# TensorE convolution loop rolled into a runtime loop over image groups, with a single patch buffer refilled in two parts and per-lot semaphores

A Trainium2 kernel in raw Bass, reviewed for correctness before it was run.

## The reference

~~~python
import numpy as np
import jax
import jax.numpy as jnp
def _softmax(x, axis=-1):
    return jax.nn.softmax(x, axis=axis)
def _gelu(x):
    return jax.nn.gelu(x, approximate=True)
def _silu(x):
    return jax.nn.silu(x)
def _sigmoid(x):
    return jax.nn.sigmoid(x)
def _layernorm(x, axis=-1, eps=1e-05):
    m = jnp.mean(x, axis=axis, keepdims=True)
    v = jnp.var(x, axis=axis, keepdims=True)
    return (x - m) / jnp.sqrt(v + eps)
def _scatter_add(tgt, idx, src, axis=0):
    return tgt.at[idx].add(src)
def _segment_sum(src, seg, n):
    return jax.ops.segment_sum(src, seg, n)
kernel_name = 'mk_conv_preact_d1_conv_nchw64_r2_faa51e'
def setup_inputs(seed: int=0):
    np.random.seed(seed)
    _w = jnp.asarray
    def _rec_inputs():
        import jax
        import jax.numpy as jnp
        _gk = jax.random.key(seed)
        x = 7.22e-05 + 1 * jax.random.normal(jax.random.fold_in(_gk, 1), (32, 32, 32, 32), jnp.float32)
        return x
    x = _rec_inputs()
    def _L0_conv_setup():
        import jax, jax.numpy as jnp
        import numpy as np
        PS = 8
        E = 8
        def patchify(x, ps):
            B, C, h, w = x.shape
            nv, nh = (h // ps, w // ps)
            xp = jnp.pad(x, ((0, 0), (0, 0), (1, 1), (1, 1)))
            k = ps + 2
            iv = jnp.arange(nv)[:, None] * ps + jnp.arange(k)[None, :]
            ih = jnp.arange(nh)[:, None] * ps + jnp.arange(k)[None, :]
            win = xp[:, :, iv[:, None, :, None], ih[None, :, None, :]]
            return win.reshape(B * nv * nh, C, k, k)
        def unpatchify(y, h, w, ps):
            y = y[:, :, 1:-1, 1:-1]
            nv, nh = (h // ps, w // ps)
            C = y.shape[1]
            p = y.reshape(-1, C, nv * nh, ps * ps)
            B = p.shape[0]
            p = p.transpose(0, 1, 3, 2)
            p = p.reshape(B, C, ps, ps, nv, nh)
            p = p.transpose(0, 1, 4, 2, 5, 3)
            return p.reshape(B, C, h, w)
        key = jax.random.key(seed)
        k1, k2, k3 = jax.random.split(key, 3)
        C = 32
        x = jax.random.normal(k1, (32, C, 32, 32), dtype=jnp.float32)
        Wg = jax.random.normal(k2, (C, E), dtype=jnp.float32) * 0.05
        bg = jnp.zeros((E,), dtype=jnp.float32)
        Wexp = jax.random.normal(k3, (E, C, C, 3, 3), dtype=jnp.float32) * 0.05
        bexp = jnp.zeros((E, C), dtype=jnp.float32)
        return {'x': x, 'Wg': Wg, 'bg': bg, 'Wexp': Wexp, 'bexp': bexp}
    _L0_conv_all = _L0_conv_setup()
    _L0_conv_in = {k: v for k, v in _L0_conv_all.items() if k in ('Wg', 'bg', 'Wexp', 'bexp')}
    del _L0_conv_all
    return {'x': x, 'L0_conv_Wg': _L0_conv_in['Wg'], 'L0_conv_bg': _L0_conv_in['bg'], 'L0_conv_Wexp': _L0_conv_in['Wexp'], 'L0_conv_bexp': _L0_conv_in['bexp']}
def reference(x, L0_conv_Wg, L0_conv_bg, L0_conv_Wexp, L0_conv_bexp):
    import jax
    import jax.numpy as jnp
    def _L0_conv_ref(x, Wg, bg, Wexp, bexp):
        import jax, jax.numpy as jnp
        import numpy as np
        PS = 8
        E = 8
        def patchify(x, ps):
            B, C, h, w = x.shape
            nv, nh = (h // ps, w // ps)
            xp = jnp.pad(x, ((0, 0), (0, 0), (1, 1), (1, 1)))
            k = ps + 2
            iv = jnp.arange(nv)[:, None] * ps + jnp.arange(k)[None, :]
            ih = jnp.arange(nh)[:, None] * ps + jnp.arange(k)[None, :]
            win = xp[:, :, iv[:, None, :, None], ih[None, :, None, :]]
            return win.reshape(B * nv * nh, C, k, k)
        def unpatchify(y, h, w, ps):
            y = y[:, :, 1:-1, 1:-1]
            nv, nh = (h // ps, w // ps)
            C = y.shape[1]
            p = y.reshape(-1, C, nv * nh, ps * ps)
            B = p.shape[0]
            p = p.transpose(0, 1, 3, 2)
            p = p.reshape(B, C, ps, ps, nv, nh)
            p = p.transpose(0, 1, 4, 2, 5, 3)
            return p.reshape(B, C, h, w)
        B, C, H, W = x.shape
        v_pad = PS - H % PS
        h_pad = PS - W % PS
        x = jnp.pad(x, ((0, 0), (0, 0), (0, v_pad), (0, h_pad)))
        h, w = (x.shape[2], x.shape[3])
        patched = patchify(x, PS)
        feat = patched.mean(axis=(2, 3))
        logits = feat @ Wg + bg
        probs = jax.nn.softmax(logits, axis=-1)
        routing = jax.nn.one_hot(jnp.argmax(logits, axis=-1), E, dtype=probs.dtype) * probs
        def expert(w_, b_):
            y = jax.lax.conv_general_dilated(patched, w_, (1, 1), 'SAME', dimension_numbers=('NCHW', 'OIHW', 'NCHW'))
            return jax.nn.relu(y + b_[None, :, None, None])
        outs = jax.vmap(expert)(Wexp, bexp)
        combined = jnp.einsum('ne,encij->ncij', routing, outs)
        y = unpatchify(combined, h, w, PS)
        return y[:, :, :H, :W]
    def _gn(v, G=32, eps=1e-05):
        B_, C_, H_, W_ = v.shape
        g = v.reshape(B_, G, C_ // G, H_, W_)
        m = jnp.mean(g, axis=(2, 3, 4), keepdims=True)
        s = jnp.var(g, axis=(2, 3, 4), keepdims=True)
        return ((g - m) / jnp.sqrt(s + eps)).reshape(v.shape)
    def _ln_c(v, eps=1e-06):
        m = jnp.mean(v, axis=1, keepdims=True)
        s = jnp.var(v, axis=1, keepdims=True)
        return (v - m) / jnp.sqrt(s + eps)
    def _ln_t(v, eps=1e-05):
        m = jnp.mean(v, axis=-1, keepdims=True)
        s = jnp.var(v, axis=-1, keepdims=True)
        return (v - m) / jnp.sqrt(s + eps)
    def _to_tokens(v):
        B_, C_, H_, W_ = v.shape
        return v.reshape(B_, C_, H_ * W_).transpose(0, 2, 1)
    def _from_tokens(t, like):
        B_, C_, H_, W_ = like.shape
        return t.transpose(0, 2, 1).reshape(B_, C_, H_, W_)
    x = x + _L0_conv_ref(_gn(x), L0_conv_Wg, L0_conv_bg, L0_conv_Wexp, L0_conv_bexp)
    return x
_drawn_inputs = setup_inputs
def setup_inputs(seed=0):
    import zlib
    import numpy as np
    out = dict(_drawn_inputs(seed))
    spreads = {'L0_conv_bg': (0.0, 0.1), 'L0_conv_bexp': (0.0, 0.8)}
    factors = {}
    for name, (base, spread) in spreads.items():
        noise = np.random.default_rng([zlib.crc32(name.encode()), seed]).standard_normal(out[name].shape)
        drawn = base * np.exp(spread * noise) if base else spread * noise
        out[name] = jnp.asarray(drawn.astype(out[name].dtype))
    for name, factor in factors.items():
        out[name] = (out[name] * factor).astype(out[name].dtype)
    return out
~~~

## The kernel before

This version passed the check below.

~~~python
from contextlib import ExitStack
import concourse.bass as bass
from concourse import mybir
B, C, H, W = 32, 32, 32, 32
E, TAPS, PS = 8, 3, 8
NB = 5
NP = NB * NB
KEEP = H // PS
GI, GROUPS = 4, B // 4
GN = GI * NP
PIX = PS * PS
WIN = PS + 2
PITCH = NB * PS + 2
ROWS = TAPS + 1
KP = ROWS * C
NW = TAPS * C
PAIR = 2 * NW
LOT, LOTS = NB, NP // NB
NCB = 6
XB = 5
SQ = 32
HALF = H * W // 2
SEG = 2
PATCH = PS * WIN
KEPT = GN * PATCH
ACT_LAYS, DVE_LAYS = (0, 1, 2, 3), (4, 5, 6, 7)
PAIRS = LOT * GI // 2
ACT_PAIRS = 5
POOL_PAIRS = PAIRS - ACT_PAIRS
POOL_AT = 32
INDICES = POOL_AT + LOTS * POOL_PAIRS
RING = 5
SPREAD = KEEP * KEEP
C_OWN, C_CODE, C_SPAN, C_HOME, C_PAIR, C_END = 0, 256, 264, 296, 496, 556
def build(nc, x, wgs, bg, wtab, ones, consts, out):
    fp32, i32 = mybir.dt.float32, mybir.dt.int32
    ALU, ACT, AX = mybir.AluOpType, mybir.ActivationFunctionType, mybir.AxisListType
    with ExitStack() as ctx:
        def sb(name, shape, dt=fp32):
            return ctx.enter_context(nc.sbuf_tensor(name, shape, dt))
        def bank(name):
            return ctx.enter_context(nc.psum_tensor(name, [128, 512], fp32))
        def sem(name):
            return ctx.enter_context(nc.semaphore(name))
        XG = [sb(f"XG{u}", [KP, GN, PATCH]) for u in range(2)]
        WS = sb("WS", [KP, RING, PAIRS, PAIR])
        WP = sb("WP", [KP, E * E * PAIR])
        XT = [sb(f"XT{i}", [128, H * W]) for i in range(XB)]
        XN = sb("XN", [128, PITCH * PITCH])
        ROWSUM = sb("ROWSUM", [128, NB * PITCH])
        WIND = sb("WIND", [128, NP * WIN * WIN])
        YT = sb("YT", [128, 2, NP * C])
        BLK = sb("BLK", [128, H * W])
        WT = BLK[0:KP, 0:E * NW]
        CONST = sb("CONST", [128, C_END])
        WGS = sb("WGS", [128, SEG * E, NP])
        PROD = sb("PROD", [128, SEG * E, NP])
        GATE = sb("GATE", [128, SEG * E])
        BG = sb("BG", [128, E])
        STATS = sb("STATS", [128, 12])
        MV = sb("MV", [128, 2])
        VAR, NEGMR, LN, ROOT, RSTD, NEWT = (sb(n, [128, 1]) for n in ("VAR", "NEGMR", "LN", "ROOT", "RSTD", "NEWT"))
        SUMS = sb("SUMS", [128, NP])
        LOGIT, LMINUS, LEXP, LCODE = (sb(n, [128, E]) for n in ("LOGIT", "LMINUS", "LEXP", "LCODE"))
        LMAX, LSUM, LPICK, PROB = (sb(n, [128, 1]) for n in ("LMAX", "LSUM", "LPICK", "PROB"))
        IDX = [sb(f"IDX{u}", [1, INDICES], i32) for u in range(2)]
        PTWO = [sb(f"PTWO{u}", [128, 2]) for u in range(2)]
        PBM = [sb(f"PBM{i}", [128, SPREAD]) for i in range(3)]
        PARTS = sb("PARTS", [128, SEG * SPREAD])
        conv_bank = [bank(f"conv_bank{i}") for i in range(NCB)]
        logit_bank, pick_bank = bank("logit_bank"), bank("pick_bank")
        windows_dram = [nc.dram_tensor(f"windows{u}", (GI * C * NP, WIN * WIN), fp32).ap() for u in range(2)]
        x_loaded = [sem(f"x_loaded{i}") for i in range(XB)]
        table_loaded, small_loaded, ones_loaded = sem("table_loaded"), sem("small_loaded"), sem("ones_loaded")
        pads_set, pairs_laid = sem("pads_set"), sem("pairs_laid")
        chain, pool_chain = sem("chain"), sem("pool_chain")
        var_ready, ln_done, root_ready, rstd_ready = sem("var_ready"), sem("ln_done"), sem("root_ready"), sem("rstd_ready")
        normalised = sem("normalised")
        windows_ready, windows_written = sem("windows_ready"), sem("windows_written")
        sums_ready, gate_ready, logits_done = sem("sums_ready"), sem("gate_ready"), sem("logits_done")
        below_max, exp_done = sem("below_max"), sem("exp_done")
        pick_ready, pick_done, index_ready = sem("pick_ready"), sem("pick_done"), sem("index_ready")
        own_ready, spread_ready = sem("own_ready"), sem("spread_ready")
        act_copied, pool_copied = sem("act_copied"), sem("pool_copied")
        taps_loaded = [sem(f"taps_loaded{u}") for u in range(2)]
        conv_done, lot_turned = sem("conv_done"), sem("lot_turned")
        out_ready, out_stored = sem("out_ready"), sem("out_stored")
        x_rows = x.rearrange("(g b) c h w -> g (b c) (h w)", b=GI)
        out_rows = out.rearrange("(g b) c h w -> g (b c) (h w)", b=GI)
        def pick_rows(engine, g, at, count):
            return nc.values_load_multi_w_load_instructions(
                IDX[g % 2][0:1, at:at + count], [engine.engine], min_val=0, max_val=(E * E - 1) * PAIR,
                skip_runtime_bounds_check_because="VectorE holds the index between 0 and the table's last pair")[1]
        def lay_even(e):
            return (bass.AP(WP, e * E * PAIR, [[E * E * PAIR, KP], [PAIR, E], [1, NW]]),
                    bass.AP(BLK, e * NW, [[H * W, KP], [0, E], [1, NW]]))
        def lay_odd(e):
            return (bass.AP(WP, e * PAIR + NW, [[E * E * PAIR, KP], [E * PAIR, E], [1, NW]]),
                    bass.AP(BLK, e * NW, [[H * W, KP], [0, E], [1, NW]]))
        block = ctx.enter_context(nc.Block())
        @block.sync
        def _(sp):
            def load_x(g):
                sp.dma_start(XT[g % XB][:], x_rows[g]).then_inc(x_loaded[g % XB], 16)
            def write_windows(g):
                sp.wait_ge(windows_ready, g + 1)
                if g > 1:
                    sp.wait_ge(taps_loaded[g % 2], 16 * TAPS * (g // 2))
                sp.dma_start(windows_dram[g % 2].rearrange("(p k) w -> p (k w)", k=NP), WIND[:]
                             ).then_inc(windows_written, 16)
            def read_patches(g):
                u = g % 2
                sp.wait_ge(windows_written, 16 * (g + 1))
                if g > 1:
                    sp.wait_ge(conv_done, LOTS * (g - 1))
                for ky in range(TAPS):
                    rows = bass.AP(XG[u], ky * KEPT, [[ROWS * KEPT, C], [PATCH, GN], [1, PATCH]])
                    sp.dma_start(rows, windows_dram[u].rearrange("(n j) w -> j n w", j=C)
                                 [:, :, ky * WIN:ky * WIN + PATCH]).then_inc(taps_loaded[u], 16)
            def stores(g):
                for q in range(2):
                    sp.wait_ge(out_ready, g * 2 + q + 1)
                    sp.dma_start(out_rows[g][:, q * HALF:(q + 1) * HALF],
                                 XT[g % XB][:, q * HALF:(q + 1) * HALF]).then_inc(out_stored, 16)
            load_x(0)
            load_x(1)
            load_x(2)
            load_x(3)
            write_windows(0)
            read_patches(0)
            write_windows(1)
            for g in range(GROUPS):
                if g > 0 and g + 3 < GROUPS:
                    if g + 3 >= XB:
                        sp.wait_ge(out_stored, 32 * (g + 3 - XB + 1))
                    load_x(g + 3)
                if g + 1 < GROUPS:
                    read_patches(g + 1)
                if g + 2 < GROUPS:
                    write_windows(g + 2)
                if g > 0:
                    stores(g - 1)
            stores(GROUPS - 1)
            sp.wait_ge(out_stored, 32 * GROUPS)
        @block.gpsimd
        def _(pool):
            def copies(g, lot):
                at = g * LOTS + lot
                index = pick_rows(pool, g, POOL_AT + lot * POOL_PAIRS, POOL_PAIRS)
                if at >= RING:
                    pool.wait_ge(conv_done, at - RING + 1)
                for i in range(POOL_PAIRS):
                    last = nc.gpsimd.tensor_copy(WS[:, at % RING, ACT_PAIRS + i, :],
                                                 WP[:, bass.ds(index[i], PAIR)])
                last.then_inc(pool_copied, 1)
            def spread(g):
                pool.wait_ge(own_ready, g + 1)
                if g > 0:
                    pool.wait_ge(spread_ready, g)
                if g > 2:
                    pool.wait_ge(out_ready, 2 * (g - 2))
                span = [CONST[:, C_SPAN + SPREAD * i:C_SPAN + SPREAD * (i + 1)] for i in range(2)]
                nc.gpsimd.tensor_scalar(PARTS[:, 0:SPREAD], span[0], PTWO[g % 2][:, 0:1], None, ALU.mult)
                nc.gpsimd.tensor_scalar(PARTS[:, SPREAD:], span[1], PTWO[g % 2][:, 1:2], None, ALU.mult
                                        ).then_inc(pool_chain, 1)
                pool.wait_ge(pool_chain, g + 1)
                nc.gpsimd.tensor_tensor(PBM[g % 3][:], PARTS[:, 0:SPREAD], PARTS[:, SPREAD:], ALU.add
                                        ).then_inc(spread_ready, 1)
            pool.wait_ge(table_loaded, 16)
            for e in range(E):
                last = nc.gpsimd.tensor_copy(*lay_even(e))
            last.then_inc(pairs_laid, 1)
            pool.wait_ge(pairs_laid, 3)
            for g in range(GROUPS):
                pool.wait_ge(index_ready, g + 1)
                for lot in range(LOTS):
                    copies(g, lot)
                    if lot == 1:
                        spread(g)
        @block.vector
        def _(dve):
            steps = [0]
            def then_next(ins):
                steps[0] += 1
                ins.then_inc(chain, 1)
                dve.wait_ge(chain, steps[0])
            def statistics(g):
                dve.wait_ge(x_loaded[g % XB], 16 * (g // XB + 1))
                for h in range(2):
                    last = nc.vector.bn_stats(STATS[:, 6 * h:6 * h + 6], XT[g % XB][:, HALF * h:HALF * (h + 1)])
                then_next(last)
                then_next(nc.vector.bn_aggr(MV[:], STATS[:]))
                nc.vector.tensor_scalar(VAR[:], MV[:, 1:2], 1e-5, None, ALU.add).then_inc(var_ready, 1)
            def deviation(g):
                dve.wait_ge(root_ready, g + 1)
                then_next(nc.vector.tensor_scalar(NEWT[:], ROOT[:], ROOT[:], VAR[:], ALU.mult, ALU.mult))
                then_next(nc.vector.tensor_scalar(NEWT[:], NEWT[:], -0.5, 1.5, ALU.mult, ALU.add))
                if g > 0:
                    dve.wait_ge(normalised, g)
                then_next(nc.vector.tensor_scalar(RSTD[:], ROOT[:], NEWT[:], None, ALU.mult))
                nc.vector.tensor_scalar(NEGMR[:], MV[:, 0:1], RSTD[:], -1.0, ALU.mult, ALU.mult).then_inc(rstd_ready, 1)
            def gate(g):
                dve.wait_ge(normalised, g + 1)
                nc.vector.tensor_reduce(
                    bass.AP(ROWSUM, 0, [[NB * PITCH, 128], [NB, H + 2], [1, KEEP]]),
                    bass.AP(XN, 0, [[PITCH * PITCH, 128], [PITCH, H + 2], [PS, KEEP], [1, WIN]]), AX.X, ALU.add)
                then_next(nc.vector.tensor_copy(bass.AP(ROWSUM, KEEP, [[NB * PITCH, 128], [NB, H + 2]]),
                                                bass.AP(XN, W, [[PITCH * PITCH, 128], [PITCH, H + 2]])))
                nc.vector.tensor_reduce(
                    SUMS[:].rearrange("p (v h) -> p v h", v=NB),
                    bass.AP(ROWSUM, 0, [[NB * PITCH, 128], [PS * NB, NB], [1, NB], [NB, WIN]]),
                    AX.X, ALU.add).then_inc(sums_ready, 1)
                dve.wait_ge(sums_ready, g + 1)
                if g > 0:
                    dve.wait_ge(logits_done, g)
                then_next(nc.vector.tensor_tensor(PROD[:], WGS[:],
                                                  bass.AP(SUMS, 0, [[NP, 128], [0, SEG * E], [1, NP]]), ALU.mult))
                nc.vector.tensor_reduce(GATE[:], PROD[:], AX.X, ALU.add).then_inc(gate_ready, 1)
            def routing(g):
                dve.wait_ge(logits_done, g + 1)
                then_next(nc.vector.scalar_tensor_tensor(LOGIT[0:GN], logit_bank[0:GN, 0:E],
                                                         1.0 / (WIN * WIN), BG[0:GN], ALU.mult, ALU.add))
                then_next(nc.vector.tensor_reduce(LMAX[0:GN], LOGIT[0:GN], AX.X, ALU.max))
                nc.vector.tensor_scalar(LMINUS[0:GN], LOGIT[0:GN], LMAX[0:GN], None,
                                        ALU.subtract).then_inc(below_max, 1)
                dve.wait_ge(below_max, g + 1)
                then_next(nc.vector.scalar_tensor_tensor(LCODE[0:GN], LMINUS[0:GN], 0.0,
                                                         CONST[0:GN, C_CODE:C_CODE + E], ALU.is_ge, ALU.mult))
                nc.vector.tensor_reduce(LPICK[0:GN], LCODE[0:GN], AX.X, ALU.min)
            def probability(g):
                dve.wait_ge(exp_done, g + 1)
                nc.vector.reciprocal(PROB[0:GN], LSUM[0:GN]).then_inc(pick_ready, 1)
            def selection(g):
                dve.wait_ge(pick_done, g + 1)
                if g > 1:
                    dve.wait_ge(act_copied, LOTS * (g - 1))
                    dve.wait_ge(pool_copied, LOTS * (g - 1))
                    dve.wait_ge(spread_ready, g - 1)
                nc.vector.tensor_scalar(IDX[g % 2][:], pick_bank[0:1, 8:8 + INDICES], float(E * (E + 1) * PAIR),
                                        float((E * E - 1) * PAIR), ALU.add, ALU.min).then_inc(index_ready, 1)
                nc.vector.tensor_copy(PTWO[g % 2][:], pick_bank[:, 0:SEG]).then_inc(own_ready, 1)
            def turn_lot(g, lot):
                at = g * LOTS + lot
                dve.wait_ge(conv_done, at + 1)
                to = bass.AP(YT, lot * LOT * C, [[2 * NP * C, 128], [C, LOT], [NP * C, 2], [1, C]])
                nc.vector.transpose(to, conv_bank[at % NCB][:, 0:LOT * PIX].rearrange("p (n s q) -> p n s q", s=2, q=SQ)
                                    ).then_inc(lot_turned, 1)
            def finish(g):
                dve.wait_ge(lot_turned, (g + 1) * LOTS)
                blocks = bass.AP(YT, 0, [[2 * NP * C, 128], [NB, KEEP], [1, KEEP], [NP * C, 2], [NP, C]])
                then_next(nc.vector.transpose(BLK[:].rearrange("p (v h s q) -> p v h s q", v=KEEP, h=KEEP, s=2), blocks))
                dve.wait_ge(spread_ready, g + 1)
                patches = BLK[:].rearrange("p (k w) -> p k w", w=PIX)
                prob = bass.AP(PBM[g % 3], 0, [[SPREAD, 128], [1, SPREAD], [0, PIX]])
                then_next(nc.vector.scalar_tensor_tensor(patches, patches, 0.0, prob, ALU.max, ALU.mult))
                for v in range(KEEP):
                    rows = XT[g % XB][:, v * PS * W:(v + 1) * PS * W].rearrange("p (i h w) -> p h i w", i=PS, h=KEEP)
                    strip = BLK[:, v * PS * W:(v + 1) * PS * W].rearrange("p (h i w) -> p h i w", i=PS, h=KEEP)
                    last = nc.vector.tensor_tensor(rows, strip, rows, ALU.add)
                    if v % 2 == 1:
                        last.then_inc(out_ready, 1)
            nc.vector.memset(XN[:], 0.0)
            nc.vector.memset(ROWSUM[:], 0.0).then_inc(pads_set, 1)
            dve.wait_ge(pads_set, 1)
            statistics(0)
            deviation(0)
            dve.wait_ge(table_loaded, 16)
            for e in DVE_LAYS[:2]:
                nc.vector.tensor_copy(*lay_odd(e))
            dve.wait_ge(small_loaded, 16 * 3)
            gate(0)
            for e in DVE_LAYS[2:]:
                last = nc.vector.tensor_copy(*lay_odd(e))
            last.then_inc(pairs_laid, 1)
            statistics(1)
            routing(0)
            probability(0)
            selection(0)
            deviation(1)
            gate(1)
            for g in range(GROUPS):
                if g + 2 < GROUPS:
                    statistics(g + 2)
                if g + 1 < GROUPS:
                    routing(g + 1)
                if g + 2 < GROUPS:
                    deviation(g + 2)
                if g + 1 < GROUPS:
                    probability(g + 1)
                if g > 0:
                    turn_lot(g - 1, LOTS - 1)
                    finish(g - 1)
                if g + 1 < GROUPS:
                    selection(g + 1)
                turn_lot(g, 0)
                turn_lot(g, 1)
                if g + 2 < GROUPS:
                    gate(g + 2)
                turn_lot(g, 2)
                turn_lot(g, 3)
            turn_lot(GROUPS - 1, LOTS - 1)
            finish(GROUPS - 1)
        @block.scalar
        def _(act):
            def root(g):
                act.wait_ge(var_ready, g + 1)
                nc.scalar.activation(LN[:], VAR[:], ACT.Ln).then_inc(ln_done, 1)
                act.wait_ge(ln_done, g + 1)
                nc.scalar.activation(ROOT[:], LN[:], ACT.Exp, scale=-0.5).then_inc(root_ready, 1)
            def normalise(g):
                act.wait_ge(rstd_ready, g + 1)
                if g > 0:
                    act.wait_ge(windows_ready, g)
                    act.wait_ge(sums_ready, g)
                inside = bass.AP(XN, PITCH + 1, [[PITCH * PITCH, 128], [PITCH, H], [1, W]])
                nc.scalar.activation(inside, XT[g % XB][:].rearrange("p (h w) -> p h w", w=W), ACT.Identity,
                                     bias=NEGMR[:], scale=RSTD[:]).then_inc(normalised, 1)
            def exponent(g):
                act.wait_ge(below_max, g + 1)
                nc.scalar.activation(LEXP[0:GN], LMINUS[0:GN], ACT.Exp, accum_out=LSUM[0:GN]).then_inc(exp_done, 1)
            def windows(g):
                act.wait_ge(normalised, g + 1)
                if g > 0:
                    act.wait_ge(windows_written, 16 * g)
                nc.scalar.copy(
                    WIND[:].rearrange("p (v h r s) -> p v h r s", v=NB, h=NB, r=WIN),
                    bass.AP(XN, 0, [[PITCH * PITCH, 128], [PS * PITCH, NB], [PS, NB], [PITCH, WIN], [1, WIN]])
                ).then_inc(windows_ready, 1)
            def copies(g, lot):
                at = g * LOTS + lot
                index = pick_rows(act, g, lot * ACT_PAIRS, ACT_PAIRS)
                if at >= RING:
                    act.wait_ge(conv_done, at - RING + 1)
                for i in range(ACT_PAIRS):
                    last = nc.scalar.copy(WS[:, at % RING, i, :], WP[:, bass.ds(index[i], PAIR)])
                last.then_inc(act_copied, 1)
            act.dma_start(WT, wtab).then_inc(table_loaded, 16)
            act.dma_start(CONST[:], consts).then_inc(small_loaded, 16)
            act.dma_start(WGS[:], wgs.rearrange("p (m k) -> p m k", k=NP)).then_inc(small_loaded, 16)
            act.dma_start(BG[:], bass.AP(bg.tensor, 0, [[0, 128], [1, E]])).then_inc(small_loaded, 16)
            for u in range(2):
                act.dma_start(bass.AP(XG[u], TAPS * KEPT, [[ROWS * KEPT, C], [1, KEPT]]), ones).then_inc(ones_loaded, 16)
            nc.scalar.preload_act_table_set("natural_log_exp_and_others")
            act.wait_ge(table_loaded, 16)
            for e in ACT_LAYS[:2]:
                nc.scalar.copy(*lay_odd(e))
            root(0)
            act.wait_ge(pads_set, 1)
            normalise(0)
            windows(0)
            for e in ACT_LAYS[2:]:
                last = nc.scalar.copy(*lay_odd(e))
            last.then_inc(pairs_laid, 1)
            root(1)
            exponent(0)
            act.wait_ge(pairs_laid, 3)
            act.wait_ge(index_ready, 1)
            copies(0, 0)
            copies(0, 1)
            normalise(1)
            windows(1)
            copies(0, 2)
            copies(0, 3)
            for g in range(GROUPS):
                if g + 2 < GROUPS:
                    root(g + 2)
                if g + 1 < GROUPS:
                    exponent(g + 1)
                if g + 2 < GROUPS:
                    normalise(g + 2)
                    windows(g + 2)
                copies(g, LOTS - 1)
                if g + 1 < GROUPS:
                    act.wait_ge(index_ready, g + 2)
                    for lot in range(LOTS - 1):
                        copies(g + 1, lot)
        @block.tensor
        def _(pe):
            def logits(g):
                pe.wait_ge(gate_ready, g + 1)
                for i in range(SEG):
                    last = nc.tensor.matmul(logit_bank[0:GN, 0:E], CONST[:, C_HOME + GN * i:C_HOME + GN * (i + 1)],
                                            GATE[:, E * i:E * (i + 1)], start=i == 0, stop=i == SEG - 1)
                last.then_inc(logits_done, 1)
            def picks(g):
                pe.wait_ge(pick_ready, g + 1)
                if g > 0:
                    pe.wait_ge(own_ready, g)
                for i in range(SEG):
                    nc.tensor.matmul(pick_bank[:, i:i + 1], CONST[0:GN, C_OWN + 128 * i:C_OWN + 128 * (i + 1)],
                                     PROB[0:GN], start=True, stop=True)
                nc.tensor.matmul(pick_bank[0:1, 8:8 + INDICES], LPICK[0:GN], CONST[0:GN, C_PAIR:C_PAIR + INDICES],
                                 start=True, stop=True).then_inc(pick_done, 1)
            def conv(g, n):
                at = g * LOTS + n // LOT
                for kx in range(TAPS):
                    for b in range(GI):
                        o = conv_bank[at % NCB][b * C:(b + 1) * C, n % LOT * PIX:(n % LOT + 1) * PIX]
                        taps = bass.AP(XG[g % 2], (b * NP + n) * PATCH + kx, [[KEPT, KP], [WIN, PS], [1, PS]])
                        column = (b % 2) * NW + kx * C
                        last = nc.tensor.matmul(o, WS[:, at % RING, n % LOT * 2 + b // 2, column:column + C], taps,
                                                start=kx == 0, stop=kx == TAPS - 1)
                return last
            pe.wait_ge(small_loaded, 16 * 3)
            logits(0)
            picks(0)
            logits(1)
            pe.wait_ge(ones_loaded, 16 * 2)
            for g in range(GROUPS):
                for lot in range(LOTS):
                    at = g * LOTS + lot
                    if lot == 0:
                        pe.wait_ge(taps_loaded[g % 2], 16 * TAPS * (g // 2 + 1))
                    pe.wait_ge(act_copied, at + 1)
                    pe.wait_ge(pool_copied, at + 1)
                    if at >= NCB:
                        pe.wait_ge(lot_turned, at - NCB + 1)
                    for n in range(lot * LOT, (lot + 1) * LOT):
                        last = conv(g, n)
                    last.then_inc(conv_done, 1)
                    if lot == 0 and g + 1 < GROUPS:
                        picks(g + 1)
                    if lot == 3 and g + 2 < GROUPS:
                        logits(g + 2)
def constants():
    import numpy as np
    c = np.zeros((128, C_END), np.float32)
    for b in range(GI):
        for ch in range(C):
            p, first = b * C + ch, NP * ch // C
            for i in range(SEG):
                if first + i < NP:
                    c[b * NP + first + i, C_OWN + 128 * i + p] = 1.0
                    c[p, C_HOME + GN * i + b * NP + first + i] = 1.0
                for v in range(KEEP):
                    for h in range(KEEP):
                        own = (NP * ch + NB * v + h) // C == first + i
                        c[p, C_SPAN + SPREAD * i + v * KEEP + h] = float(own)
    c[:, C_CODE:C_CODE + E] = np.arange(E) - E
    for b in range(GI):
        for n in range(NP):
            lot, pair = n // LOT, n % LOT * 2 + b // 2
            at = lot * ACT_PAIRS + pair if pair < ACT_PAIRS else POOL_AT + lot * POOL_PAIRS + pair - ACT_PAIRS
            c[b * NP + n, C_PAIR + at] = PAIR * (1 if b % 2 else E)
    return c
def gate_layout(wg):
    import numpy as np
    g = np.zeros((128, SEG, E, NP), np.float32)
    for p in range(128):
        ch = p % C
        for k in range(NP):
            n, j = divmod(NP * ch + k, C)
            g[p, n - NP * ch // C, :, k] = wg[j]
    return g.reshape(128, SEG * E * NP)
def table_layout(wexp, bexp):
    import numpy as np
    t = np.zeros((C, ROWS, E, TAPS, C), np.float32)
    t[:, 0:TAPS] = wexp.transpose(2, 3, 0, 4, 1)
    t[0, TAPS, :, 0, :] = bexp
    return t.reshape(KP, E * NW)
def kernel(x, L0_conv_Wg, L0_conv_bg, L0_conv_Wexp, L0_conv_bexp):
    import numpy as np
    import concourse.bacc as bacc
    from concourse.bass_utils import run_bass_kernel_spmd
    nc = bacc.Bacc("TRN2", target_bir_lowering=False, num_devices=1)
    given = {"x": x, "wgs": gate_layout(np.asarray(L0_conv_Wg)), "bg": L0_conv_bg,
             "wtab": table_layout(np.asarray(L0_conv_Wexp), np.asarray(L0_conv_bexp)), "ones": np.ones((C, KEPT), np.float32), "consts": constants()}
    arrays = {name: np.ascontiguousarray(a) for name, a in given.items()}
    args = [nc.dram_tensor(name, a.shape, mybir.dt.from_np(a.dtype), kind="ExternalInput").ap()
            for name, a in arrays.items()]
    out = nc.dram_tensor("out", (B, C, H, W), mybir.dt.float32, kind="ExternalOutput").ap()
    build(nc, *args, out)
    result = run_bass_kernel_spmd(nc, [arrays], core_ids=[0])
    return result.results[0]["out"]
~~~

## The change

TensorE's program becomes one runtime loop over the eight image groups, so its body must name the same operands on every trip. The patch buffer `XG`, the weight ring and the convolution banks therefore get addresses that depend only on the lot, and each wait in the loop compares a semaphore with `turn` or a multiple of it. `XG` becomes a single buffer refilled in two parts, each as soon as the lots that read it are done. Small VectorE memsets supply the initial bank credits and the increments for the gate and pick work that the last trips no longer have.

~~~diff
--- before.py
+++ after.py
@@ -15,9 +15,9 @@
 KP = ROWS * C
 NW = TAPS * C
 PAIR = 2 * NW
 LOT, LOTS = NB, NP // NB
-NCB = 6
+NCB = LOTS
 XB = 5
 SQ = 32
 HALF = H * W // 2
 SEG = 2
@@ -28,9 +28,12 @@
 ACT_PAIRS = 5
 POOL_PAIRS = PAIRS - ACT_PAIRS
 POOL_AT = 32
 INDICES = POOL_AT + LOTS * POOL_PAIRS
-RING = 5
+RING = LOTS
+PART = (0, 2, LOTS)
+SPLITS = len(PART) - 1
+READS_OF_PART = 16 * TAPS * GI
 SPREAD = KEEP * KEEP
 C_OWN, C_CODE, C_SPAN, C_HOME, C_PAIR, C_END = 0, 256, 264, 296, 496, 556
 def build(nc, x, wgs, bg, wtab, ones, consts, out):
     fp32, i32 = mybir.dt.float32, mybir.dt.int32
@@ -41,9 +44,10 @@
         def bank(name):
             return ctx.enter_context(nc.psum_tensor(name, [128, 512], fp32))
         def sem(name):
             return ctx.enter_context(nc.semaphore(name))
-        XG = [sb(f"XG{u}", [KP, GN, PATCH]) for u in range(2)]
+        XG = sb("XG", [KP, GN, PATCH])
+        SPARE = sb("SPARE", [128, LOTS + 3])
         WS = sb("WS", [KP, RING, PAIRS, PAIR])
         WP = sb("WP", [KP, E * E * PAIR])
         XT = [sb(f"XT{i}", [128, H * W]) for i in range(XB)]
         XN = sb("XN", [128, PITCH * PITCH])
@@ -76,15 +80,19 @@
         chain, pool_chain = sem("chain"), sem("pool_chain")
         var_ready, ln_done, root_ready, rstd_ready = sem("var_ready"), sem("ln_done"), sem("root_ready"), sem("rstd_ready")
         normalised = sem("normalised")
         windows_ready, windows_written = sem("windows_ready"), sem("windows_written")
-        sums_ready, gate_ready, logits_done = sem("sums_ready"), sem("gate_ready"), sem("logits_done")
+        sums_ready, logits_done = sem("sums_ready"), sem("logits_done")
+        first_gates_ready, gate_ready = sem("first_gates_ready"), sem("gate_ready")
         below_max, exp_done = sem("below_max"), sem("exp_done")
-        pick_ready, pick_done, index_ready = sem("pick_ready"), sem("pick_done"), sem("index_ready")
+        first_pick_ready, pick_ready = sem("first_pick_ready"), sem("pick_ready")
+        pick_done, index_ready = sem("pick_done"), sem("index_ready")
         own_ready, spread_ready = sem("own_ready"), sem("spread_ready")
-        act_copied, pool_copied = sem("act_copied"), sem("pool_copied")
-        taps_loaded = [sem(f"taps_loaded{u}") for u in range(2)]
-        conv_done, lot_turned = sem("conv_done"), sem("lot_turned")
+        act_copied = [sem(f"act_copied{lot}") for lot in range(LOTS)]
+        pool_copied = [sem(f"pool_copied{lot}") for lot in range(LOTS)]
+        taps_loaded = [sem(f"taps_loaded{part}") for part in range(SPLITS)]
+        conv_done = sem("conv_done")
+        bank_free = [sem(f"bank_free{lot}") for lot in range(LOTS)]
         out_ready, out_stored = sem("out_ready"), sem("out_stored")
         x_rows = x.rearrange("(g b) c h w -> g (b c) (h w)", b=GI)
         out_rows = out.rearrange("(g b) c h w -> g (b c) (h w)", b=GI)
         def pick_rows(engine, g, at, count):
@@ -104,20 +112,24 @@
                 sp.dma_start(XT[g % XB][:], x_rows[g]).then_inc(x_loaded[g % XB], 16)
             def write_windows(g):
                 sp.wait_ge(windows_ready, g + 1)
                 if g > 1:
-                    sp.wait_ge(taps_loaded[g % 2], 16 * TAPS * (g // 2))
+                    for part in range(SPLITS):
+                        sp.wait_ge(taps_loaded[part], READS_OF_PART * (g - 1))
                 sp.dma_start(windows_dram[g % 2].rearrange("(p k) w -> p (k w)", k=NP), WIND[:]
                              ).then_inc(windows_written, 16)
-            def read_patches(g):
-                u = g % 2
+            def read_part(g, part):
+                first, last = PART[part] * LOT, PART[part + 1] * LOT
                 sp.wait_ge(windows_written, 16 * (g + 1))
-                if g > 1:
-                    sp.wait_ge(conv_done, LOTS * (g - 1))
+                if g > 0:
+                    sp.wait_ge(conv_done, LOTS * (g - 1) + PART[part + 1])
                 for ky in range(TAPS):
-                    rows = bass.AP(XG[u], ky * KEPT, [[ROWS * KEPT, C], [PATCH, GN], [1, PATCH]])
-                    sp.dma_start(rows, windows_dram[u].rearrange("(n j) w -> j n w", j=C)
-                                 [:, :, ky * WIN:ky * WIN + PATCH]).then_inc(taps_loaded[u], 16)
+                    for b in range(GI):
+                        rows = bass.AP(XG, ky * KEPT + (b * NP + first) * PATCH,
+                                       [[ROWS * KEPT, C], [PATCH, last - first], [1, PATCH]])
+                        source = windows_dram[g % 2].rearrange("(b n j) w -> b j n w", b=GI, j=C)[b]
+                        sp.dma_start(rows, source[:, first:last, ky * WIN:ky * WIN + PATCH]
+                                     ).then_inc(taps_loaded[part], 16)
             def stores(g):
                 for q in range(2):
                     sp.wait_ge(out_ready, g * 2 + q + 1)
                     sp.dma_start(out_rows[g][:, q * HALF:(q + 1) * HALF],
@@ -126,21 +138,24 @@
             load_x(1)
             load_x(2)
             load_x(3)
             write_windows(0)
-            read_patches(0)
+            for part in range(SPLITS):
+                read_part(0, part)
             write_windows(1)
             for g in range(GROUPS):
+                if g + 2 < GROUPS:
+                    write_windows(g + 2)
                 if g > 0 and g + 3 < GROUPS:
                     if g + 3 >= XB:
                         sp.wait_ge(out_stored, 32 * (g + 3 - XB + 1))
                     load_x(g + 3)
                 if g + 1 < GROUPS:
-                    read_patches(g + 1)
-                if g + 2 < GROUPS:
-                    write_windows(g + 2)
+                    read_part(g + 1, 0)
                 if g > 0:
                     stores(g - 1)
+                if g + 1 < GROUPS:
+                    read_part(g + 1, 1)
             stores(GROUPS - 1)
             sp.wait_ge(out_stored, 32 * GROUPS)
         @block.gpsimd
         def _(pool):
@@ -151,9 +166,9 @@
                     pool.wait_ge(conv_done, at - RING + 1)
                 for i in range(POOL_PAIRS):
                     last = nc.gpsimd.tensor_copy(WS[:, at % RING, ACT_PAIRS + i, :],
                                                  WP[:, bass.ds(index[i], PAIR)])
-                last.then_inc(pool_copied, 1)
+                last.then_inc(pool_copied[lot], 1)
             def spread(g):
                 pool.wait_ge(own_ready, g + 1)
                 if g > 0:
                     pool.wait_ge(spread_ready, g)
@@ -214,9 +229,10 @@
                 if g > 0:
                     dve.wait_ge(logits_done, g)
                 then_next(nc.vector.tensor_tensor(PROD[:], WGS[:],
                                                   bass.AP(SUMS, 0, [[NP, 128], [0, SEG * E], [1, NP]]), ALU.mult))
-                nc.vector.tensor_reduce(GATE[:], PROD[:], AX.X, ALU.add).then_inc(gate_ready, 1)
+                nc.vector.tensor_reduce(GATE[:], PROD[:], AX.X, ALU.add
+                                        ).then_inc(gate_ready if g > 1 else first_gates_ready, 1)
             def routing(g):
                 dve.wait_ge(logits_done, g + 1)
                 then_next(nc.vector.scalar_tensor_tensor(LOGIT[0:GN], logit_bank[0:GN, 0:E],
                                                          1.0 / (WIN * WIN), BG[0:GN], ALU.mult, ALU.add))
@@ -228,14 +244,15 @@
                                                          CONST[0:GN, C_CODE:C_CODE + E], ALU.is_ge, ALU.mult))
                 nc.vector.tensor_reduce(LPICK[0:GN], LCODE[0:GN], AX.X, ALU.min)
             def probability(g):
                 dve.wait_ge(exp_done, g + 1)
-                nc.vector.reciprocal(PROB[0:GN], LSUM[0:GN]).then_inc(pick_ready, 1)
+                nc.vector.reciprocal(PROB[0:GN], LSUM[0:GN]).then_inc(pick_ready if g > 0 else first_pick_ready, 1)
             def selection(g):
                 dve.wait_ge(pick_done, g + 1)
                 if g > 1:
-                    dve.wait_ge(act_copied, LOTS * (g - 1))
-                    dve.wait_ge(pool_copied, LOTS * (g - 1))
+                    for lot in range(LOTS):
+                        dve.wait_ge(act_copied[lot], g - 1)
+                        dve.wait_ge(pool_copied[lot], g - 1)
                     dve.wait_ge(spread_ready, g - 1)
                 nc.vector.tensor_scalar(IDX[g % 2][:], pick_bank[0:1, 8:8 + INDICES], float(E * (E + 1) * PAIR),
                                         float((E * E - 1) * PAIR), ALU.add, ALU.min).then_inc(index_ready, 1)
                 nc.vector.tensor_copy(PTWO[g % 2][:], pick_bank[:, 0:SEG]).then_inc(own_ready, 1)
@@ -243,11 +260,12 @@
                 at = g * LOTS + lot
                 dve.wait_ge(conv_done, at + 1)
                 to = bass.AP(YT, lot * LOT * C, [[2 * NP * C, 128], [C, LOT], [NP * C, 2], [1, C]])
                 nc.vector.transpose(to, conv_bank[at % NCB][:, 0:LOT * PIX].rearrange("p (n s q) -> p n s q", s=2, q=SQ)
-                                    ).then_inc(lot_turned, 1)
+                                    ).then_inc(bank_free[lot], 1)
             def finish(g):
-                dve.wait_ge(lot_turned, (g + 1) * LOTS)
+                for lot in range(LOTS):
+                    dve.wait_ge(bank_free[lot], g + 2)
                 blocks = bass.AP(YT, 0, [[2 * NP * C, 128], [NB, KEEP], [1, KEEP], [NP * C, 2], [NP, C]])
                 then_next(nc.vector.transpose(BLK[:].rearrange("p (v h s q) -> p v h s q", v=KEEP, h=KEEP, s=2), blocks))
                 dve.wait_ge(spread_ready, g + 1)
                 patches = BLK[:].rearrange("p (k w) -> p k w", w=PIX)
@@ -258,8 +276,10 @@
                     strip = BLK[:, v * PS * W:(v + 1) * PS * W].rearrange("p (h i w) -> p h i w", i=PS, h=KEEP)
                     last = nc.vector.tensor_tensor(rows, strip, rows, ALU.add)
                     if v % 2 == 1:
                         last.then_inc(out_ready, 1)
+            for lot in range(LOTS):
+                nc.vector.memset(SPARE[:, lot:lot + 1], 0.0).then_inc(bank_free[lot], 1)
             nc.vector.memset(XN[:], 0.0)
             nc.vector.memset(ROWSUM[:], 0.0).then_inc(pads_set, 1)
             dve.wait_ge(pads_set, 1)
             statistics(0)
@@ -286,8 +306,10 @@
                 if g + 2 < GROUPS:
                     deviation(g + 2)
                 if g + 1 < GROUPS:
                     probability(g + 1)
+                else:
+                    nc.vector.memset(SPARE[:, LOTS:LOTS + 1], 0.0).then_inc(pick_ready, 1)
                 if g > 0:
                     turn_lot(g - 1, LOTS - 1)
                     finish(g - 1)
                 if g + 1 < GROUPS:
@@ -295,8 +317,10 @@
                 turn_lot(g, 0)
                 turn_lot(g, 1)
                 if g + 2 < GROUPS:
                     gate(g + 2)
+                else:
+                    nc.vector.memset(SPARE[:, LOTS + GROUPS - g:LOTS + GROUPS - g + 1], 0.0).then_inc(gate_ready, 1)
                 turn_lot(g, 2)
                 turn_lot(g, 3)
             turn_lot(GROUPS - 1, LOTS - 1)
             finish(GROUPS - 1)
@@ -332,15 +356,14 @@
                 if at >= RING:
                     act.wait_ge(conv_done, at - RING + 1)
                 for i in range(ACT_PAIRS):
                     last = nc.scalar.copy(WS[:, at % RING, i, :], WP[:, bass.ds(index[i], PAIR)])
-                last.then_inc(act_copied, 1)
+                last.then_inc(act_copied[lot], 1)
             act.dma_start(WT, wtab).then_inc(table_loaded, 16)
             act.dma_start(CONST[:], consts).then_inc(small_loaded, 16)
             act.dma_start(WGS[:], wgs.rearrange("p (m k) -> p m k", k=NP)).then_inc(small_loaded, 16)
             act.dma_start(BG[:], bass.AP(bg.tensor, 0, [[0, 128], [1, E]])).then_inc(small_loaded, 16)
-            for u in range(2):
-                act.dma_start(bass.AP(XG[u], TAPS * KEPT, [[ROWS * KEPT, C], [1, KEPT]]), ones).then_inc(ones_loaded, 16)
+            act.dma_start(bass.AP(XG, TAPS * KEPT, [[ROWS * KEPT, C], [1, KEPT]]), ones).then_inc(ones_loaded, 16)
             nc.scalar.preload_act_table_set("natural_log_exp_and_others")
             act.wait_ge(table_loaded, 16)
             for e in ACT_LAYS[:2]:
                 nc.scalar.copy(*lay_odd(e))
@@ -375,54 +398,54 @@
                     for lot in range(LOTS - 1):
                         copies(g + 1, lot)
         @block.tensor
         def _(pe):
-            def logits(g):
-                pe.wait_ge(gate_ready, g + 1)
+            def logits():
                 for i in range(SEG):
                     last = nc.tensor.matmul(logit_bank[0:GN, 0:E], CONST[:, C_HOME + GN * i:C_HOME + GN * (i + 1)],
                                             GATE[:, E * i:E * (i + 1)], start=i == 0, stop=i == SEG - 1)
                 last.then_inc(logits_done, 1)
-            def picks(g):
-                pe.wait_ge(pick_ready, g + 1)
-                if g > 0:
-                    pe.wait_ge(own_ready, g)
+            def picks():
                 for i in range(SEG):
                     nc.tensor.matmul(pick_bank[:, i:i + 1], CONST[0:GN, C_OWN + 128 * i:C_OWN + 128 * (i + 1)],
                                      PROB[0:GN], start=True, stop=True)
                 nc.tensor.matmul(pick_bank[0:1, 8:8 + INDICES], LPICK[0:GN], CONST[0:GN, C_PAIR:C_PAIR + INDICES],
                                  start=True, stop=True).then_inc(pick_done, 1)
-            def conv(g, n):
-                at = g * LOTS + n // LOT
+            def conv(n):
+                lot = n // LOT
                 for kx in range(TAPS):
                     for b in range(GI):
-                        o = conv_bank[at % NCB][b * C:(b + 1) * C, n % LOT * PIX:(n % LOT + 1) * PIX]
-                        taps = bass.AP(XG[g % 2], (b * NP + n) * PATCH + kx, [[KEPT, KP], [WIN, PS], [1, PS]])
+                        o = conv_bank[lot][b * C:(b + 1) * C, n % LOT * PIX:(n % LOT + 1) * PIX]
+                        taps = bass.AP(XG, (b * NP + n) * PATCH + kx, [[KEPT, KP], [WIN, PS], [1, PS]])
                         column = (b % 2) * NW + kx * C
-                        last = nc.tensor.matmul(o, WS[:, at % RING, n % LOT * 2 + b // 2, column:column + C], taps,
+                        last = nc.tensor.matmul(o, WS[:, lot, n % LOT * 2 + b // 2, column:column + C], taps,
                                                 start=kx == 0, stop=kx == TAPS - 1)
                 return last
             pe.wait_ge(small_loaded, 16 * 3)
-            logits(0)
-            picks(0)
-            logits(1)
-            pe.wait_ge(ones_loaded, 16 * 2)
-            for g in range(GROUPS):
+            pe.wait_ge(first_gates_ready, 1)
+            logits()
+            pe.wait_ge(first_pick_ready, 1)
+            picks()
+            pe.wait_ge(first_gates_ready, 2)
+            logits()
+            pe.wait_ge(ones_loaded, 16)
+            with nc.tensor.Fori(1, GROUPS + 1) as turn:
                 for lot in range(LOTS):
-                    at = g * LOTS + lot
+                    if lot in PART:
+                        pe.wait_ge(taps_loaded[PART.index(lot)], turn * READS_OF_PART)
+                    pe.wait_ge(act_copied[lot], turn)
+                    pe.wait_ge(pool_copied[lot], turn)
+                    pe.wait_ge(bank_free[lot], turn)
+                    for n in range(lot * LOT, (lot + 1) * LOT):
+                        last = conv(n)
+                    last.then_inc(conv_done, 1)
                     if lot == 0:
-                        pe.wait_ge(taps_loaded[g % 2], 16 * TAPS * (g // 2 + 1))
-                    pe.wait_ge(act_copied, at + 1)
-                    pe.wait_ge(pool_copied, at + 1)
-                    if at >= NCB:
-                        pe.wait_ge(lot_turned, at - NCB + 1)
-                    for n in range(lot * LOT, (lot + 1) * LOT):
-                        last = conv(g, n)
-                    last.then_inc(conv_done, 1)
-                    if lot == 0 and g + 1 < GROUPS:
-                        picks(g + 1)
-                    if lot == 3 and g + 2 < GROUPS:
-                        logits(g + 2)
+                        pe.wait_ge(pick_ready, turn)
+                        pe.wait_ge(own_ready, turn)
+                        picks()
+                    if lot == 3:
+                        pe.wait_ge(gate_ready, turn)
+                        logits()
 def constants():
     import numpy as np
     c = np.zeros((128, C_END), np.float32)
     for b in range(GI):
~~~

## The check

The check is the build for the chip, then a run in the instruction-level simulator with its race detector on. The run must end, and the outputs must be finite and agree with the reference within bounds. The ways it can end:

A. it passes
B. a data race: two accesses to the same memory (SBUF, PSUM or DRAM) that nothing orders, a PSUM bank conflict among them
C. a semaphore race: a wait that different increments can meet, or an increment or clear that is not ordered with a wait and can change what the wait sees
D. deadlock or hang: instructions wait on each other for ever, whether the build finds the cycle, the simulator stops, or the run times out
E. NaN or inf turns up in an output or on the way
F. wrong values: finite, but they differ from the reference by more than the check allows
G. a read of memory that was never written or still holds another tile's data, or an access out of bounds
H. the build refuses the kernel: no space, an operand or instruction that the hardware rules do not allow, or a check of the builder such as low-precision accumulation
I. the chip stops the program with an error

## The review, before the run

The constants give GROUPS = 8, LOTS = 5, RING = NCB = 5 and READS_OF_PART = 16·3·4 = 192. `turn` runs 1 to 8.

**XG, now single.** SP writes it and PE reads it. `PART = (0, 2, 5)` assigns patches 0–9 to part 0 and 10–24 to part 1.
- `sp.wait_ge(conv_done, LOTS * (g - 1) + PART[part + 1])` waits for 5(g−1)+2 or 5(g−1)+5. Those are exactly the lots of the previous group that read the part.
- A patch read reaches at most offset 2+70+7 = 79, which is below 80, so it never enters the neighbouring patch.
- PE waits for `turn * READS_OF_PART`, which is 12 DMAs of 16 per turn. The next refill of a part cannot be issued until PE has passed that wait, so no later increments mix in.
- The ones rows are partitions 4j+3. The refills write 4j+ky with ky below 3.
- The source `"(b n j) w -> b j n w"` gives row (25b+n)·32+j, as the old `(n j)` form did.

**windows_dram.** `write_windows(g)` waits on both `taps_loaded` semaphores for 192(g−1), which covers the reads of groups 0 to g−2. The write therefore cannot overtake a read of the same half.

**windows_written.** The new SP order issues `write_windows(g+2)` before `read_part(g+1, ·)` waits for 16(g+2), so a later DMA on that semaphore may be in flight. Partial increments cannot substitute for write g+1. ACT's `windows(g+2)` already waited for 16(g+2) before raising `windows_ready`, and SP waited on that before issuing. The increments are thus totally ordered.

**Convolution banks.** `bank_free[lot]` gets one memset increment plus one per `turn_lot`. At turn t PE needs t, which is the memset plus groups 0 to t−2. `finish(g)` needs g+2, which is the memset plus groups 0 to g. Five convolution banks and two others fit in eight.

**WS ring.** `copies` still waits for `conv_done` at 5(g−1)+lot+1. PE waits for `act_copied[lot]` and `pool_copied[lot]` at `turn`. `selection(g)` checks all five lots at g−1 before reusing `IDX`.

**Gates.** `first_gates_ready` counts 2. `gate_ready` gets six increments from gates 2–7 and two memsets at g = 6 and 7, so 8 increments meet 8 waits. The surplus logits at turns 7 and 8 overwrite `logit_bank` only after VectorE's `routing(7)` read, because the g = 6 memset follows it in VectorE order. `GATE` has no later writer.

**Picks.** `pick_ready` gets seven increments from probabilities 1–7 and one memset, 8 in all. `own_ready` reaches 8 at `selection(7)`. The surplus picks at turn 8 therefore write `pick_bank` after its last read.

**SPARE.** Columns 0–4, 5, 7 and 6 are used within a width of 8. Nothing reads them.

**Deadlock.**
- SP at trip g waits first for ACT's `windows(g+2)`. That needs x of group g+2, loaded by trip g−1, and logits from PE group g−1 lot 3. The taps for that lot were issued at the end of trip g−2.
- `stores(g-1)` before `read_part(g+1, 1)` needs `finish(g-1)`, which needs group g−1's convolutions and `spread(g-1)`.
- PE's lot 4 needs `turn_lot(g-1, 4)`, which precedes that `finish`.
- At g = 7 the pick memset comes before `turn_lot(6, 4)`, so PE's lot 0 is not blocked.

No cycle appears.

**Numerics and space.** Matmul order, flags and layouts are unchanged. Quadrants separate the four images, and each patch's accumulation closes before the next opens in its columns. SBUF use falls by about 32,000 bytes per partition.

**Least trust.** `with nc.tensor.Fori(1, GROUPS + 1) as turn` with register-valued waits such as `turn * READS_OF_PART` is the weakest place. It relies on builder and race-detector support that no other line here exercises. The in-flight `windows_written` increment comes second.

Chances: A 0.72, B 0.05, C 0.07, D 0.04, E 0.01, F 0.02, G 0.01, H 0.07, I 0.01.

Forecast: A

## The result

The version passed the check.

## An earlier try

An earlier version of this change failed with a data race:

~~~text
RaceCondition: Single-core race (core 0)
WRITE(SPARE) without proper synchronization with prior op WRITE(SPARE) which is DVE instruction #1, but this WRITE is only synchronized with DVE instructions through #0.
Prior Instruction I-1895 : DVE Memset out=[dt.float32@SPARE_set:[[1, 128], [1, 1]]] mode=Const constant=0  update:S[bank_free0]++1
Current Instruction I-1896 : DVE Memset out=[dt.float32@SPARE_set:[[1, 128], [1, 1]]] mode=Const constant=0  update:S[bank_free1]++1
~~~

From that version to this one:

~~~diff
--- before.py
+++ after.py
@@ -46,7 +46,7 @@
         def sem(name):
             return ctx.enter_context(nc.semaphore(name))
         XG = sb("XG", [KP, GN, PATCH])
-        SPARE = sb("SPARE", [128, 1])
+        SPARE = sb("SPARE", [128, LOTS + 3])
         WS = sb("WS", [KP, RING, PAIRS, PAIR])
         WP = sb("WP", [KP, E * E * PAIR])
         XT = [sb(f"XT{i}", [128, H * W]) for i in range(XB)]
@@ -278,7 +278,7 @@
                     if v % 2 == 1:
                         last.then_inc(out_ready, 1)
             for lot in range(LOTS):
-                nc.vector.memset(SPARE[:], 0.0).then_inc(bank_free[lot], 1)
+                nc.vector.memset(SPARE[:, lot:lot + 1], 0.0).then_inc(bank_free[lot], 1)
             nc.vector.memset(XN[:], 0.0)
             nc.vector.memset(ROWSUM[:], 0.0).then_inc(pads_set, 1)
             dve.wait_ge(pads_set, 1)
@@ -308,7 +308,7 @@
                 if g + 1 < GROUPS:
                     probability(g + 1)
                 else:
-                    nc.vector.memset(SPARE[:], 0.0).then_inc(pick_ready, 1)
+                    nc.vector.memset(SPARE[:, LOTS:LOTS + 1], 0.0).then_inc(pick_ready, 1)
                 if g > 0:
                     turn_lot(g - 1, LOTS - 1)
                     finish(g - 1)
@@ -319,7 +319,7 @@
                 if g + 2 < GROUPS:
                     gate(g + 2)
                 else:
-                    nc.vector.memset(SPARE[:], 0.0).then_inc(gate_ready, 1)
+                    nc.vector.memset(SPARE[:, LOTS + GROUPS - g:LOTS + GROUPS - g + 1], 0.0).then_inc(gate_ready, 1)
                 turn_lot(g, 2)
                 turn_lot(g, 3)
             turn_lot(GROUPS - 1, LOTS - 1)
~~~

## Why

**The `SPARE` memsets.** This is the only point on which two of the runs shown differ. In the earlier try `SPARE` was `[128, 1]`, and every memset wrote `SPARE[:]`. The detector stopped at the memset that raises `bank_free1`. It writes the same bytes as the memset that raises `bank_free0`, with no wait between the two.

The version that passed differs only in `SPARE`'s width and columns:
- `SPARE[:, lot:lot + 1]` covers columns 0–4.
- The pick memset takes column 5.
- `LOTS + GROUPS - g` gives 7 at g = 6 and 6 at g = 7.

All eight bytes-ranges are disjoint and fit `[128, LOTS + 3]`. That nothing reads `SPARE` is no protection: the reported pair is two writes. Whether the later pick and gate memsets also needed their own columns is not settled, because the tool stopped at the first pair.

**Bank credits.** PE waits on `bank_free[lot]` for `turn` before it raises `conv_done`. `turn_lot` waits on `conv_done` before its transpose raises `bank_free[lot]`. The memset supplies the missing credit for turn 1; without it both sides would wait for ever (not run). Because of that credit, `finish(g)` must ask for `g + 2`. Asking for `g + 1` would not cover the last transposes into `YT` (not run).

**Single `XG`.** A refill waits for `LOTS * (g - 1) + PART[part + 1]`, which is 2 or 5 lots into the previous group. Lots 0–1 read patches 0–9 and lots 2–4 read 10–24, so the bytes replaced have been consumed. Each refill is 3·4 DMAs of 16, or 192, matching `turn * READS_OF_PART`. The refill for the next turn cannot start before PE has passed the present wait, so the sum cannot be met by increments from two turns. A smaller lot count in that wait would let DMAs overwrite patches still to be read (not run).

**`windows_written`.** `write_windows(g + 2)` is now issued before `read_part(g + 1, 0)` waits for 16(g+2). Partial increments of the newer DMA could have met that wait for an older one. They cannot here: `windows(g + 2)` on ScalarE first runs `act.wait_ge(windows_written, 16 * g)` with its own argument, hence 16(g+2). SP waits for the `windows_ready` which follows that. With two `WIND` buffers and a looser wait this would no longer hold (not run).

**Surplus trips.** The loop body is the same on all eight turns, so PE also runs logits on turns 7 and 8 and picks on turn 8.
- `gate_ready` gets six increments from gates 2–7 and two from memsets.
- `pick_ready` gets seven from probabilities 1–7 and one from a memset.
- `own_ready` reaches 8 at `selection(7)`.

The g = 6 gate memset follows `routing(7)` in VectorE order, so `logit_bank` has had its last read. Turn 8's picks follow `own_ready` at 8, so `pick_bank` has too. Without these memsets PE would stop on a wait that nothing raises (not run).

**The loop.** The earlier try has the same `Fori` and reached a race report on Vector instructions, and the final version ran to its end. Register-valued waits are therefore accepted by the build and the simulator.

The counts for credits, refills, windows and surplus trips rest on the code plus one pass; no run leaves one of them out.

## On a chip

The pass leaves open how the runtime loop and its register-valued waits behave and perform on silicon; nothing shown settles that. The order between DMAs on one semaphore rests on waits for full totals, which the Trainium skill's page "DMA: Bandwidth & Descriptors" asks for, and on the code for keeping newer DMAs out of those totals.

## The review in hindsight

The forecast was right. What decided it was counting each semaphore over all eight turns, including the surplus ones: "8 increments meet 8 waits" for the gates, and the memset plus earlier groups for `bank_free`. The `windows_written` step was also sound: it saw that the new order leaves a later DMA in flight, and closed the doubt through ScalarE's wait.

One reason was thin. On `SPARE` the review listed the columns and the width, then closed with "Nothing reads them". The earlier try shows that back-to-back Vector writes to the same bytes are reported as a race with no reader at all. Disjoint columns are what removed the reported pair of writes, and the review did not say that this is why they matter. The least trust went to `Fori` with register-valued waits, which the run accepted; the part that had actually failed before was the dummy memsets.

## What to carry to other kernels

When an instruction is added only for its semaphore increment, check its output bytes as for any other write: two such VectorE writes to one place, with no wait between them, were reported here as a race. When a loop is rolled so that every trip has the same waits, count increments on the first and last trips, and find what supplies the missing ones and what the surplus work overwrites. When a DMA is moved ahead of a wait on its own semaphore that counts only older DMAs, show that all earlier DMAs on that semaphore have landed before it is issued.
